# A change to a kernel

A Trainium2 kernel in raw Bass. Each change is traced through the code before it is run; then its result is given, and at the end why.

## The inputs

From the reference program:

~~~python
kernel_name = 'mk_seq_preln_d4_jaxref_r8_8ac91a'
~~~

The reference program's inputs, by name, type and shape:

~~~text
L0_attn_x: float32 [1, 2048, 128]
L0_attn_ln1_g: float32 [128]
L0_attn_ln1_b: float32 [128]
L0_attn_in_proj_w: float32 [128, 512]
L0_attn_conv_w: float32 [256, 1, 4]
L0_attn_conv_b: float32 [256]
L0_attn_x_proj_w: float32 [256, 40]
L0_attn_dt_proj_w: float32 [8, 256]
L0_attn_dt_proj_b: float32 [256]
L0_attn_A_log: float32 [256, 16]
L0_attn_D: float32 [256]
L0_attn_out_proj_w: float32 [256, 128]
L0_attn_ln2_g: float32 [128]
L0_attn_ln2_b: float32 [128]
L0_attn_ffn_w1: float32 [128, 512]
L0_attn_ffn_b1: float32 [512]
L0_attn_ffn_w2: float32 [512, 128]
L0_attn_ffn_b2: float32 [128]
L0_ffn_gate_w: float32 [128, 8]
L0_ffn_gate_b: float32 [8]
L0_ffn_w1: float32 [8, 128, 512]
L0_ffn_b1: float32 [8, 512]
L0_ffn_w2: float32 [8, 512, 128]
L0_ffn_b2: float32 [8, 128]
L1_attn_Wq: float32 [128, 128]
L1_attn_bq: float32 [128]
L1_attn_Wk: float32 [128, 128]
L1_attn_bk: float32 [128]
L1_attn_Wv: float32 [128, 128]
L1_attn_bv: float32 [128]
L1_attn_gamma: float32 [1]
L1_ffn_router_w: float32 [8, 128]
L1_ffn_w_gate: float32 [8, 128, 512]
L1_ffn_w_up: float32 [8, 128, 512]
L1_ffn_w_down: float32 [8, 512, 128]
L2_attn_Wq: float32 [128, 128]
L2_attn_bq: float32 [128]
L2_attn_Wk: float32 [128, 128]
L2_attn_bk: float32 [128]
L2_attn_Wv: float32 [128, 128]
L2_attn_bv: float32 [128]
L2_attn_Wo: float32 [128, 128]
L2_attn_bo: float32 [128]
L2_ffn_gate_w: float32 [128, 8]
L2_ffn_gate_b: float32 [8]
L2_ffn_w1: float32 [8, 128, 128]
L2_ffn_b1: float32 [8, 128]
L2_ffn_w2: float32 [8, 128, 128]
L2_ffn_b2: float32 [8, 128]
L2_ffn_w3: float32 [8, 128, 128]
L2_ffn_b3: float32 [8, 128]
L3_attn_w_qkv: float32 [128, 384]
L3_attn_w_o: float32 [128, 128]
L3_ffn_w1_w: float32 [512, 128]
L3_ffn_w1_s: float32 [512]
L3_ffn_w2_w: float32 [512, 128]
L3_ffn_w2_s: float32 [512]
L3_ffn_h1_w: float32 [512, 512]
L3_ffn_h1_s: float32 [512]
L3_ffn_h2_w: float32 [512, 512]
L3_ffn_h2_s: float32 [512]
L3_ffn_w3_w: float32 [128, 512]
L3_ffn_w3_s: float32 [128]
~~~

## The kernel

This version passes the check below. Parts that the changes do not touch are left out, as marked.

~~~python
from collections import namedtuple
from contextlib import ExitStack, contextmanager
import concourse.bass as bass
from concourse import mybir
F32 = mybir.dt.float32
BF16 = mybir.dt.bfloat16
U32 = mybir.dt.uint32
ALU = mybir.AluOpType
ACT = mybir.ActivationFunctionType
AX = mybir.AxisListType
ENGINE = mybir.EngineType
EVERY_ENGINE = [ENGINE.PE, ENGINE.Activation, ENGINE.Pool, ENGINE.DVE, ENGINE.SP]
P = 128
# ... lines 14 to 19 left out
class Core:
    def __init__(self, nc, ctx, t):
        self.nc, self.ctx, self.t = nc, ctx, t
        self.N = t["x"].shape[0]
        self.T = self.N // P
        self.C = self.T // CT
# ... lines 26 to 28 left out
        self.X = self.sb("X", [P, self.T, P])
# ... lines 30 to 51 left out
        ROWS = (self.E * self.T + self.E) * P
# ... lines 53 to 71 left out
    def fill(self, sp):
        sp.wait_ge(self.made_blank, 1)
        E, REGION = self.E, self.REGION
        for n in ("moe0", "moe1"):
            for e in range(E):
                rows = self.slots[n][e * REGION:(e + 1) * REGION].rearrange("(b p) r -> p b r", p=P)
                sp.dma_start(rows, self.blank[:, e, None, :].to_broadcast([P, REGION // P, self.ROW])).then_inc(self.filled, 16)
# ... lines 79 to 89 left out
    def sb(self, name, shape, dt=F32, ctx=None):
        return (ctx or self.ctx).enter_context(self.nc.sbuf_tensor(name, shape, dt))
    def sem(self, name):
        handle = self.nc.alloc_semaphore(name=name)
        self.part_sems.append(handle)
        return handle
# ... lines 96 to 102 left out
    def norm_stats(self, h, X=None):
        v = self.nc.vector
        X = self.X if X is None else X
# ... lines 106 to 116 left out
    def norm_rows(self, L0, c, X=None, keep=None):
        v = self.nc.vector
        X = self.X if X is None else X
# ... lines 120 to 129 left out
    def norm_vector(self, L0, X=None, keep=None):
# ... lines 131 to 210 left out
def mamba(k, r):
    nc, t, N, C, T = k.nc, k.t, k.N, k.C, k.T
# ... lines 213 to 215 left out
    R = t["dt_proj_w"].shape[0]
# ... lines 217 to 220 left out
    BC = 2 * NS
# ... lines 222 to 224 left out
    sb = lambda name, shape, dt=F32: k.sb(name, shape, dt, tmp)
# ... lines 226 to 230 left out
    with tmp:
# ... lines 232 to 350 left out
        def project_gpsimd(pool):
# ... lines 352 to 357 left out
            g.affine_select(out=k.ident[:], in_=k.ident[:], compare_op=ALU.not_equal, fill=1.0, base=0,
                            pattern=[[-1, P]], channel_multiplier=1).then_inc(c_id, 1)
# ... lines 360 to 373 left out
            def select(part):
                g.affine_select(out=chosen[:], in_=chosen[:], compare_op=ALU.not_equal, fill=1.0, base=-32 * part,
                                pattern=[[-1, BC]], channel_multiplier=1).then_inc(m_sel, 1)
                pool.wait_ge(m_sel, part)
            def add_bias(c):
                pool.wait_ge(s_xo, c + 1)
                xt = k.X[:, tiles_of(c), :]
                g.tensor_tensor(xt, xt, w2b[:, None, :].to_broadcast([P, CT, P]), ALU.add).then_inc(s_xb, 1)
# ... lines 382 to 389 left out
            g.iota(k.each[:], pattern=[[1, k.E]], base=0, channel_multiplier=0, **exact)
            g.iota(k.first_row[:], pattern=[[k.REGION, k.E]], base=0, channel_multiplier=0, **exact)
            g.iota(k.step[:], pattern=[[1, k.step.shape[1]]], base=0, channel_multiplier=0, **exact)
            g.iota(k.token[:], pattern=[[k.N, 2], [1, T]], base=0, channel_multiplier=T)
            pool.wait_ge(c_more, 1)
            g.affine_select(out=k.tri[:], in_=k.tri[:], compare_op=ALU.is_gt, fill=0.0, base=0, pattern=[[1, P]],
                            channel_multiplier=-1)
            g.iota(k.blank[:, :, P].bitcast(U32), pattern=[[P, 2 * k.E]], base=2 * k.N, channel_multiplier=1)\
# ... lines 398 to 407 left out
            for c in range(2, C):
                pool.wait_ge(s_xop, c - 1)
                xt = k.X[:, tiles_of(c), :]
                g.tensor_tensor(xt, xt, w2b[:, None, :].to_broadcast([P, CT, P]), ALU.add).then_inc(s_xb, 1)
        def project_vector(dve):
# ... lines 413 to 473 left out
            v.tensor_tensor(taps_w[:, :, 0:P], bank[4][:].rearrange("p (k d) -> p k d", d=P),
                            inw[:, None, 0:P].to_broadcast([P, KC, P]), ALU.mult).then_inc(s_tw, 1)
# ... lines 476 to 575 left out
        def project_scalar(act):
# ... lines 577 to 580 left out
            def spread_sel(a, b):
                act.wait_ge(m_sel, 3)
                nc.scalar.activation(sel[:, a:b, :], chosen[:, a:b, None].to_broadcast([P, b - a, P]), ACT.Copy)\
# ... lines 584 to 642 left out
        def scan_sync(sp):
            k.fill(sp)
# ... lines 645 to 816 left out
        def scan_vector(dve, first_rest):
# ... lines 818 to 826 left out
            for u in range(U):
# ... lines 828 to 836 left out
                v.tensor_tensor(dBx[:, u % 2, :, 0:w], dtx[:, :, c * CW:c * CW + w],
                                b_bank[:, None, 0:w].to_broadcast([P, H, w]), ALU.mult).then_inc(q_dBx, 1)
# ... lines 839 to 909 left out
        def scan_gpsimd(pool):
# ... lines 911 to 927 left out
            def rest_of_dBx(u):
# ... lines 929 to 931 left out
                g.tensor_tensor(dBx[:, u % 2, :, WD:CW], dtx[:, :, c * CW + WD:(c + 1) * CW],
                                Bs[:, u % 2, None, :].to_broadcast([P, H, CW - WD]), ALU.mult).then_inc(q_rest, 1)
            for u in range(U):
# ... lines 935 to 937 left out
                g.tensor_tensor(hC[:, u % 2], h[:, u % 2], Cs[:, u % 2, None, :].to_broadcast([P, H, CW]),
# ... lines 939 to 994 left out
class Routing:
    def __init__(self, k, name, gated):
        t, C, T, E = k.t, k.C, k.T, k.E
        self.k, self.name, self.gated = k, name, gated
        self.tmp = ExitStack()
        sb = lambda n, shape, dt=F32: k.sb(f"{name}_{n}", shape, dt, self.tmp)
        kept = k.part_sems
        k.part_sems = []
        sem = lambda n: k.sem(f"{name}_r_{n}")
# ... lines 1004 to 1010 left out
        self.here, self.before = sb("here", [P, C, E]), sb("before", [P, C + 1, E], BF16)
# ... lines 1012 to 1092 left out
    def ranks(self, pe, c):
# ... lines 1094 to 1100 left out
        k.nc.tensor.matmul(dst.rearrange("p (t e) -> p t e", e=E), k.onesb[:],
                           self.before[:, c, None, :].to_broadcast([P, CT, E]), start=False, stop=False)
# ... lines 1103 to 1109 left out
    def choose(self, dve, c):
# ... lines 1111 to 1117 left out
        else:
            step(v.tensor_tensor(self.lg[:, of(c)], logits, self.gb[:, None, :].to_broadcast([P, CT, E]), ALU.add))
# ... lines 1120 to 1127 left out
        for j in range(2):
            last = v.tensor_tensor(self.pick[j][:, of(c)], self.tf[:, of(c), j][:, :, None].to_broadcast([P, CT, E]),
                                   k.each[:, None, :].to_broadcast([P, CT, E]), ALU.is_equal)
# ... lines 1131 to 1135 left out
    def slots_of(self, dve, c):
# ... lines 1137 to 1143 left out
        step(v.tensor_tensor(self.rank[:, of(c)], ranks, k.first_row[:, None, :].to_broadcast([P, CT, E]), ALU.add))
# ... lines 1145 to 1166 left out
def experts(k, r, early, first):
    nc, t, C, T, E = k.nc, k.t, k.C, k.T, k.E
# ... lines 1169 to 1172 left out
    NT = 2 * T + E - 1
# ... lines 1174 to 1176 left out
    sb = lambda n, shape, dt=F32: k.sb(f"{name}_{n}", shape, dt, tmp)
    sem = lambda n: k.sem(f"{name}_{n}")
# ... lines 1179 to 1181 left out
    with tmp:
# ... lines 1183 to 1192 left out
        who, gone, left, base = (sb(n, [P, NT]) for n in ("who", "gone", "left", "base"))
# ... lines 1194 to 1235 left out
        with nc.Block() as block:
# ... lines 1237 to 1365 left out
            def _(dve):
# ... lines 1367 to 1373 left out
                every = lambda a, m: a[:, None, :].to_broadcast([P, m, E])
# ... lines 1375 to 1384 left out
                per_tile = lambda a: a[:, :, None].to_broadcast([P, E, T])
                step(v.tensor_copy(total[:], bank[5][:, 0:E]))
                step(v.tensor_scalar(base[:, 0:T], k.step[:, 0:T], float(P), None, ALU.mult))
                step(v.tensor_tensor(over[:], per_tile(total), base[:, None, 0:T].to_broadcast([P, E, T]), ALU.is_gt))
# ... lines 1389 to 1393 left out
                step(v.tensor_tensor(past[:], every(ends, NT), at[:, :, None].to_broadcast([P, NT, E]), ALU.is_le))
# ... lines 1395 to 1399 left out
                step(v.scalar_tensor_tensor(out=base[:], in0=who[:], scalar=float(k.REGION), in1=left[:], op0=ALU.mult,
# ... lines 1401 to 1403 left out
                v.tensor_copy(basei[:], base[:]).then_inc(s_table, 1)
# ... lines 1405 to 1412 left out
                def inner(i):
# ... lines 1414 to 1420 left out
                    else:
                        bias = ba[:, bass.ds(experts_of[i], 1), :].rearrange("p o f -> p (o f)")
                        wait(dve, s_hT, i - 1)
                        v.tensor_tensor(tiles_of(h1[:, i % 2, :]), tiles_of(bank[1 + i % 2][:]),
                                        bias[:, :, None].to_broadcast([P, FB, P]), ALU.add).then_inc(s_h1, 1)
# ... lines 1426 to 1463 left out
def linear(k, r):
    nc, t, C, T = k.nc, k.t, k.C, k.T
# ... lines 1466 to 1468 left out
    sb = lambda n, shape, dt=F32: k.sb("lin_" + n, shape, dt, tmp)
    sem = lambda n: k.sem("lin_" + n)
    with tmp:
# ... lines 1472 to 1486 left out
        with nc.Block() as block:
# ... lines 1488 to 1558 left out
            def _(dve):
# ... lines 1560 to 1606 left out
                def add_bias(c):
                    v.tensor_tensor(tiles_of(c), tiles_of(c), bank[5][:, None, 0:P].to_broadcast([P, CT, P]), ALU.add)\
# ... lines 1609 to 1625 left out
def deep(k, norm, window):
    nc, t, C, T, E = k.nc, k.t, k.C, k.T, k.E
    L0, bank = norm.L0, k.bank
    RING, ROWS, PROBS, COMB, PICK = 16, 6, 8, 11, 22
# ... lines 1630 to 1632 left out
    sb = lambda n, shape, dt=F32: k.sb("deep_" + n, shape, dt, tmp)
    sem = lambda n: k.sem("deep_" + n)
    units = E * C
    with tmp:
# ... lines 1637 to 1657 left out
        s_lg, s_lge, s_mx, s_ex, s_sc, s_pt, s_top, s_cb, s_ct, s_cte = (
# ... lines 1659 to 1766 left out
        def scalar(act):
# ... lines 1768 to 1773 left out
            def exponentials():
                act.wait_ge(s_mx, 2)
                nc.scalar.activation(lg[:], lg[:], ACT.Exp, bias=mx[:], accum_out=sm[:]).then_inc(s_ex, 1)
# ... lines 1777 to 1818 left out
        def vector(dve, after_add):
# ... lines 1820 to 1831 left out
            dve.wait_ge(s_ex, 1)
# ... lines 1833 to 1842 left out
            wide = lambda a: a[:, :, None].to_broadcast([P, T, E])
# ... lines 1844 to 1846 left out
            every = k.each[:, None, :].to_broadcast([P, T, E])
# ... lines 1848 to 1852 left out
            three = lambda a: a[:, :, None, :].to_broadcast([P, T, 3, E])
# ... lines 1854 to 1871 left out
                ins.then_inc(s_vs, 1)
                dve.wait_ge(s_vs, m)
            dve.wait_ge(s_v, units)
            at = lambda a: v3[:, a * E:(a + 1) * E]
            vstep(v_.tensor_reduce(v[:], vc[:], AX.X, ALU.add))
            vstep(v_.tensor_copy(at(0), v[:]))
            vstep(v_.tensor_tensor(vrest[0][:], v[:], at(0), ALU.subtract))
            vstep(v_.tensor_copy(at(1), vrest[0][:]))
            vstep(v_.tensor_tensor(vrest[1][:], vrest[0][:], at(1), ALU.subtract))
            vstep(v_.tensor_copy(at(2), vrest[1][:]))
            dve.wait_ge(s_vt, 1)
            v_.tensor_copy(v3T[0:PARTS3, :], bank[0][:].bitcast(BF16)[0:PARTS3, 0:P]).then_inc(s_vte, 1)
            for c in range(C):
                dve.wait_ge(s_o, c + 1)
                xt = k.X[:, c * CT:(c + 1) * CT, :]
                v_.tensor_tensor(xt, bank[(1 + c) % C][:].rearrange("p (i d) -> p i d", i=CT), xt, ALU.add).then_inc(s_x, 1)
                after_add(dve, c, s_x)
        yield Engines(sync, gpsimd, tensor, scalar, vector), (s_x, C)
class Mixer:
    HEADS, HD = 16, P // 16
    G, R, RV, SLOTS, CONST, WINDOW = 8, 5, 7, 8, 6, 64
    SCALE = float(P // 16) ** -0.5
    def __init__(self, k, name, windowed):
        self.k, self.name, self.windowed, self.tmp, self.sems = k, name, windowed, ExitStack(), []
        HEADS, HD, SLOTS = self.HEADS, self.HD, self.SLOTS
        self.masked = 0
        self.BW = self.WINDOW if windowed else P
        self.HW = self.BW + P
        self.MW = self.HW if windowed else P
        sb = lambda n, shape, dt=F32: k.sb(f"{name}_{n}", shape, dt, self.tmp)
        self.wqkv = sb("wqkv", [P, 3 * P])
        self.bqkv = None if windowed else sb("bqkv", [P, 3 * P])
        self.wo = sb("wo", [P, P])
        self.bo = None if windowed else sb("bo", [P, P])
# ... lines 1906 to 1912 stand in the diff
        self.mp = sb("mp", [P, HEADS, SLOTS, HD], BF16)
        self.V = sb("V", [P, self.RV, HEADS, 32])
        self.kT = sb("kT", [P, self.R, self.G, 2, P], BF16)
        self.norm2max = None if windowed else sb("norm2max", [P, 2 * HEADS])
        self.lw, self.s_zero, self.s_fixed, self.s_mask, self.s_scaled = (
            self.sem(n) for n in ("weights", "zeroed", "columns", "masks", "scaled"))
    def sem(self, name):
        handle = self.k.nc.alloc_semaphore(name=f"{self.name}_{name}")
        self.sems.append(handle)
        return handle
    def load(self, sp):
        t, name = self.k.t, self.name
        if self.windowed:
            loads = [(self.wqkv[:], t[name + "_wqkv"]), (self.cs[:], t["rotary"].rearrange("(t p) a d -> p t a d", p=P))]
        else:
            spread = lambda n: t[f"{name}_{n}"].partition_broadcast(P)
            loads = [(self.wqkv[:, a * P:(a + 1) * P], t[f"{name}_w{n}"]) for a, n in enumerate("qkv")]
            loads += [(self.bqkv[:, a * P:(a + 1) * P], spread(f"b{n}")) for a, n in enumerate("qkv")]
            loads.append((self.bo[:], spread("bo")))
        loads.append((self.wo[:], t[name + "_wo"]))
        for dst, src in loads:
            sp.dma_start(dst, src).then_inc(self.lw, 16)
        self.loads = 16 * len(loads)
    LOADS = {True: 48, False: 128}
    def scale(self, e):
        e.wait_ge(self.lw, self.LOADS[self.windowed])
        for a in [self.wqkv] + ([] if self.windowed else [self.bqkv]):
            last = e.tensor_scalar(a[:, 0:P], a[:, 0:P], self.SCALE, None, ALU.mult)
        last.then_inc(self.s_scaled, 1)
    def zeros(self, e):
        for a in [self.mp] + self.qp + self.kp:
            e.memset(a[:], 0.0)
            yield
        for r in range(self.RV):
            e.memset(self.V[:, r], 0.0)
            yield
        for r in range(self.R):
            for half in (slice(0, 4), slice(4, 8)):
                last = e.memset(self.kT[:, r, half], 0.0)
                if half.start == 0 or r < self.R - 1:
                    yield
        if not self.windowed:
            last = e.memset(self.norm2max[:], 0.0)
        last.then_inc(self.s_zero, 1)
        yield
        e.wait_ge(self.s_zero, 1)
        C = self.CONST
        e.memset(self.V[:, :, :, self.HD], 1.0)
        for i in range(2):
            e.memset(self.kp[i][:, :, C, 0:3], 1.0)
            if not self.windowed:
                e.memset(self.kp[i][:, :, C, 4], 1.0)
                e.memset(self.qp[i][:, :, C, 5], 1.0)
                e.memset(self.qp[i][:, :, C, 6 + i], 1.0)
                e.memset(self.kp[i][:, :, C, 7 - i], -float(P))
            last = e.memset(self.qp[i][:, :, C, 3], 1.0)
        last.then_inc(self.s_fixed, 1)
        yield
        self.scale(e)
        yield
    def made(self, pool, ins):
        self.masked += 1
        ins.then_inc(self.s_mask, 1)
        pool.wait_ge(self.s_mask, self.masked)
    def masks(self, pool):
        g = self.k.nc.gpsimd
        windowed, BW, HW, MW = self.windowed, self.BW, self.HW, self.MW
        def mask(dst, sign, parts):
            at = 0
            for width, base in (parts if windowed else parts[1:]):
                out = self.maskf[:, :, at:at + width]
                at += width
                pat = lambda f: [[0, 2], [-f * sign, width]]
                self.made(pool, g.memset(out, 0.0))
                self.made(pool, g.affine_select(out=out, in_=out, compare_op=ALU.is_ge, fill=MASKED, base=base,
                                                pattern=pat(1), channel_multiplier=sign))
                if windowed:
                    self.made(pool, g.affine_select(out=out, in_=out, compare_op=ALU.is_ge, fill=MASKED,
                                                    base=self.WINDOW - base, pattern=pat(-1), channel_multiplier=-sign))
                yield
            if dst is self.q_mask:
                if not windowed:
                    self.made(pool, g.memset(dst[:, 0:BW], 0.0))
                self.made(pool, g.tensor_copy(dst[:, HW - MW:HW], self.maskf[:, 0, :]))
            else:
# ... lines 1998 to 2005 stand in the diff
            yield
    def columns(self, pool):
        g = self.k.nc.gpsimd
        pool.wait_ge(self.s_zero, 1)
        for u in range(2):
            before = self.kT[:, self.R - 1, :, u, :]
            self.made(pool, g.affine_select(out=before, in_=before, compare_op=ALU.not_equal, fill=MASKED,
                                            base=-(64 * u + self.CONST * self.HD + 3), pattern=[[0, self.G], [0, P]],
                                            channel_multiplier=1))
            yield
        if not self.windowed:
            wide = lambda a: a[:, :, None].to_broadcast([P, self.HEADS, 1])
            for i in range(2):
# ... lines 2019 to 2025 stand in the diff
        engine.wait_ge(self.s_scaled, 1)
@contextmanager
def softmax_mixer(k, m, norm, ahead=None):
    nc, t, C, T = k.nc, k.t, k.C, k.T
    bank, name, windowed = k.bank, m.name, m.windowed
    HEADS, HD, G, R, RV, SLOTS, CONST = m.HEADS, m.HD, m.G, m.R, m.RV, m.SLOTS, m.CONST
    BW, HW, MW = m.BW, m.HW, m.MW
    wqkv, bqkv, wo, bo, cs = m.wqkv, m.bqkv, m.wo, m.bo, m.cs
    q_mask, k_mask, qp, kp, mp, V, kT, norm2max = m.q_mask, m.k_mask, m.qp, m.kp, m.mp, m.V, m.kT, m.norm2max
    OWN = 2
    tmp = ExitStack()
    sb = lambda n, shape, dt=F32: k.sb(f"{name}_{n}", shape, dt, tmp)
    sem = lambda n: k.sem(f"{name}_{n}")
    with tmp:
        raw = sb("raw", [P, 2, 3 * P])
        rot = [sb(f"rot{i}", [P, 4, 2 * HEADS, HD // 2]) for i in range(OWN + 1)] if windowed else None
        turned = [sb(f"turned{i}", [P, 2, HEADS, HD]) for i in range(OWN + 1)] if windowed else None
        left_pool = sb("left", [P, 2, 2, HEADS, HD])
        mx = sb("mx", [P, 2, HEADS])
        mleft = sb("mleft", [P, 2, HEADS])
        qT = sb("qT", [P, 3, G, P], BF16)
        q2 = sb("q2", [P, 2, G, P], BF16)
        pb = sb("pb", [P, 4, 2 * HW])
        osb = sb("osb", [P, 4, P])
        rec = sb("rec", [P, HEADS])
        on = sb("on", [P, HEADS, HD])
        onT = sb("onT", [P, P])
        square = None if windowed else sb("square", [P, 2, HEADS, HD])
        norm2 = None if windowed else sb("norm2", [P, 2 * HEADS])
        X0 = None if windowed else sb("X0", [P, T, P])
        own = pb[:].rearrange("p b w -> p (b w)")[:, 0:OWN * 4 * P].rearrange("p (i n a h d) -> p i n a h d", i=OWN, n=2, a=2,
                                                                            h=HEADS)
        left = [own[:, 0], own[:, 1], left_pool]
        bf16_bank = lambda b: bank[b][:].bitcast(BF16)
        heads_of = lambda a: a.rearrange("p (h d) -> p h d", d=HD)
        who = lambda y: min(y, OWN)
        qk_of = lambda y: (turned[who(y)][:] if windowed else
                           raw[:, y % 2, 0:2 * P].rearrange("p (a h d) -> p a h d", a=2, d=HD))
# ... lines 2064 to 2069 stand in the diff
        s_osb, s_t4, s_rec, s_on, s_t1, s_onT, s_pr, s_x, s_nm, s_x0 = (
            sem(n) for n in ("osb", "to_q", "rec", "on", "to_d", "onT", "proj", "x", "norm2", "X0"))
        def wait(engine, sem, count):
            if count > 0:
                engine.wait_ge(sem, count)
        def rotated(engine, y, half):
            engine.wait_ge(*((s_rot_v, 2 * y + half) if y < OWN else (s_rot_p, 2 * (y - OWN) + half)))
        def parted(engine, y, steps):
            engine.wait_ge(*((s_sp_v, 4 * y + steps) if y < OWN else (s_sp_p, 4 * (y - OWN) + steps)))
        if ahead:
            ahead.added = s_x
        inside = lambda y: 0 <= y < T
        FIRST = -2
        EARLY = FIRST + 5
        only_here = ExitStack()
        below = k.sb(name + "_below", [P, HEADS, HW], BF16, only_here)
        qkv_bank = lambda y: bank[2 + y] if y < EARLY else bank[6]
        def sync(sp):
            pass
        def qkv(pe, y):
            pe.wait_ge(k.ln_ev, norm.L0 + y // CT + 1)
            if y >= EARLY:
                wait(pe, s_raw, y)
                wait(pe, s_qT, min(y - 1, T))
            nc.tensor.matmul(qkv_bank(y)[:, 0:3 * P], k.xnT[:, y * P:(y + 1) * P], wqkv[:], start=True, stop=True)\
                .then_inc(s_qkv, 1)
        def turn(pe, y, src, n, done):
            parted(pe, y, 4)
            for g in range(G):
                last = nc.tensor.transpose(bf16_bank(n)[:, g * P:(g + 1) * P],
                                           src[y % 2][:, 2 * g:2 * g + 2].rearrange("p h s d -> p (h s d)"),
                                           k.identb[:])
            last.then_inc(done, 1)
        def turn_q(pe, y):
            if y >= EARLY - 1:
                wait(pe, s_raw, min(y + 2, T))
            wait(pe, s_qT, y)
            turn(pe, y, qp, 6, s_tq)
        def turn_k(pe, y):
            wait(pe, s_q2, y - 2)
            turn(pe, y, kp, 5, s_tk)
        def turn_maxima(pe, y):
            pe.wait_ge(s_mp, 5 * y + 5)
            pe.wait_ge(s_kT, 2 * min(y + 3, T))
            for g in range(G):
                last = nc.tensor.transpose(bf16_bank(5)[:, g * P:(g + 1) * P],
                                           mp[:, 2 * g:2 * g + 2].rearrange("p h s d -> p (h s d)"), k.identb[:])
            last.then_inc(s_mt, 1)
        def masked(out):
            dst = out[:, 0:2 * HW].rearrange("p (j q) -> p j q", j=2)[:, :, HW - MW:HW]
            nc.tensor.matmul(dst, k.identb[:], k_mask[:], start=True, stop=False, skip_group_check=True)
        def first_pass(pe, y, g):
            if g == 0:
                pe.wait_ge(s_qT, y + 1)
                pe.wait_ge(s_kT, 2 * (y + 1))
            wait(pe, s_mx, y * G + (g - 1))
            out = bank[g % 2]
            both = out[:, 0:2 * HW].rearrange("p (j q) -> p j q", j=2)
            for s, (a, b) in enumerate(((0, BW), (BW, HW))):
                last = nc.tensor.matmul(both[:, :, a:b], qT[:, y % 3, g, :], kT[:, (y - 1 + s) % R, g, :, P - (b - a):P],
                                        start=(s == 0), stop=(s == 1), skip_group_check=True)
            last.then_inc(s_s, 1)
        def second_pass(pe, y, g):
            if g == 0:
                if y == 0:
                    pe.wait_ge(s_raw, EARLY)
# ... lines 2136 to 2153 stand in the diff
                    last = nc.tensor.matmul(bank[4][32 * u:32 * u + 32, m * P:m * P + b - a],
                                            V[:, (y - 1 + s) % RV, 4 * m + u, :],
                                            pb[:, g % 4, j * HW + a:j * HW + b],
                                            start=(s == 1), stop=(s == 0), skip_group_check=True)
            last.then_inc(s_pv, 1)
        def to_queries(pe, y):
            pe.wait_ge(s_osb, y + 1)
            wait(pe, s_x, y)
            for m in range(4):
                last = nc.tensor.transpose(bank[7][:, m * P:(m + 1) * P], osb[:, m, :], k.ident[:])
            last.then_inc(s_t4, 1)
        def to_features(pe, y):
            pe.wait_ge(s_on, y + 1)
            nc.tensor.transpose(bank[7][:, 0:P], on[:].rearrange("p h d -> p (h d)"), k.ident[:]).then_inc(s_t1, 1)
        def project(pe, y):
            pe.wait_ge(s_onT, y + 1)
            nc.tensor.matmul(bank[7][:, P:2 * P], onT[:], wo[:], start=True, stop=True).then_inc(s_pr, 1)
        def tensor(pe):
            m.ready(pe)
            norm.turn(pe, 0, bank[7])
            for y in range(EARLY):
                qkv(pe, y)
            turn_q(pe, 0)
            turn_k(pe, 0)
            turn_q(pe, 1)
            for y in range(FIRST, T + 2):
                if 1 <= y + 3 < C:
                    norm.turn(pe, y + 3, bank[7])
                for w in range(G):
                    if inside(y):
                        second_pass(pe, y, w)
                    if inside(y + 2):
                        first_pass(pe, y + 2, w)
                    if w == 0 and inside(y - 2):
                        project(pe, y - 2)
                    if w == 1 and inside(y + 3):
                        turn_k(pe, y + 3)
                    if w == 1 and inside(y - 1):
                        values(pe, y - 1, 3)
                    if w == 3 and inside(y + 5):
                        qkv(pe, y + 5)
                    if w in (3, 5, 7) and inside(y):
                        values(pe, y, (w - 3) // 2)
                    if w == 4 and inside(y - 1):
                        to_queries(pe, y - 1)
                    if w == 5 and inside(y + 1):
                        turn_maxima(pe, y + 1)
                    if w == 6 and inside(y - 1):
                        to_features(pe, y - 1)
                    if w == 7 and inside(y + 4):
# ... lines 2204 to 2212 left out
        def high_parts(act, y):
# ... lines 2214 to 2220 left out
            wide = lambda a: a[:, :, None, :].to_broadcast([P, HEADS, 3, HD])
            nc.scalar.activation(qp[y % 2][:, :, 2:5, :], wide(qk[:, 0]), ACT.Copy)
            nc.scalar.activation(kp[y % 2][:, :, 0:3, :], wide(qk[:, 1]), ACT.Copy).then_inc(s_hi, 1)
# ... lines 2224 to 2227 left out
        def take_qT(act, y):
            act.wait_ge(s_tq, y + 1)
            wait(act, s_s, G * (y - 2))
            wait(act, s_q2, y - 2)
            nc.scalar.activation(qT[:, y % 3].rearrange("p g q -> p (g q)"), bf16_bank(6), ACT.Copy).then_inc(s_qT, 1)
        def take_kT(act, y, u):
            act.wait_ge(s_tk, y + 1)
            wait(act, s_t, G * (y - R + 2))
            rows = slice(64 * u, 64 * u + 64)
            nc.scalar.activation(kT[rows, y % R, :, u, :], bf16_bank(5)[rows, :].rearrange("p (g q) -> p g q", g=G),
                                 ACT.Copy).then_inc(s_kT, 1)
        def weights(act, y, w):
            n = y * G + w
            wait(act, s_pv, (n - 4) // 2 + 1)
            act.wait_ge(s_t, n + 1)
            nc.scalar.activation(pb[:, w % 4, :], bank[2 + w % 2][:, 0:2 * HW], ACT.Exp).then_inc(s_ex, 1)
# ... lines 2244 to 2247 left out
        def scalar(act):
# ... lines 2249 to 2265 left out
            for y in range(FIRST, T + 1):
                if 1 <= y + 3 < C:
                    norm.take(act, y + 3, bank[7])
                for w in range(G):
                    if inside(y):
                        weights(act, y, w)
                    if w == 0 and inside(y + 3):
                        take_qT(act, y + 3)
                    if w == 2 and inside(y - 1) and not windowed:
                        copy_values(act, y - 1)
                    if w in (first_k, first_k + 1) and inside(y + 3):
                        take_kT(act, y + 3, w - first_k)
                    if w == 4 and windowed and inside(y + 5):
                        take_raw(act, y + 5)
                    if w == 5 and inside(y + 5):
                        take_V(act, y + 5)
                    if w == (7 if windowed else 6) and inside(y + 5):
# ... lines 2283 to 2293 left out
        def maximum(dve, y, g):
            dve.wait_ge(s_s, y * G + (g + 1))
            if g == 0:
                wait(dve, s_mp, 5 * (y - 1))
            for j in range(2):
                last = nc.vector.tensor_tensor_reduce(out=below[:, 2 * g + j, :], in0=bank[g % 2][:, j * HW:(j + 1) * HW], in1=q_mask[:],
# ... lines 2300 to 2302 left out
        def lengths(pool, y):
            g = nc.gpsimd
            pool.wait_ge(s_raw, y + 1)
            wait(pool, s_longest, y)
            g.tensor_tensor(square[:], qk_of(y), qk_of(y), ALU.mult).then_inc(s_nm, 1)
            pool.wait_ge(s_nm, 4 * y + 1)
            g.tensor_tensor(square[:, :, :, 0:4], square[:, :, :, 0:4], square[:, :, :, 4:8], ALU.add).then_inc(s_nm, 1)
            pool.wait_ge(s_nm, 4 * y + 2)
            g.tensor_tensor(square[:, :, :, 0:2], square[:, :, :, 0:2], square[:, :, :, 2:4], ALU.add).then_inc(s_nm, 1)
            pool.wait_ge(s_nm, 4 * y + 3)
            ends = square[:].rearrange("p a h d -> p (a h) d")
            g.tensor_tensor(norm2[:], ends[:, :, 0], ends[:, :, 1], ALU.add).then_inc(s_nm, 1)
# ... lines 2315 to 2318 left out
        def split_maxima(dve, y, n):
            v = nc.vector
            at = lambda n: mp[:, :, CONST, n]
            if n == 0:
                dve.wait_ge(s_mx, y * G + G)
# ... lines 2324 to 2336 left out
        def maxima_onto_q(dve, y):
            dve.wait_ge(s_mt, y + 1)
            wait(dve, s_t, G * (y - 1))
            flat = lambda a: a.rearrange("p g q -> p (g q)")
            nc.vector.tensor_tensor(flat(q2[:, y % 2]), flat(qT[:, y % 3]), bf16_bank(5), ALU.add).then_inc(s_q2, 1)
# ... lines 2342 to 2345 left out
        def normalise(dve, y):
# ... lines 2347 to 2351 left out
            nc.vector.tensor_tensor(on[:], cols[:, :, 0:HD], rec[:, :, None].to_broadcast([P, HEADS, HD]), ALU.mult)\
# ... lines 2353 to 2357 left out
        def add(dve, y):
            dve.wait_ge(s_pr, y + 1)
            base = k.X if windowed else X0
            if y == 0 and not windowed:
                dve.wait_ge(s_x0, 1)
            nc.vector.tensor_tensor(k.X[:, y, :], bank[7][:, P:2 * P], base[:, y, :], ALU.add).then_inc(s_x, 1)
        def rotate(engine, e, y):
            engine.wait_ge(s_raw, y + 1)
            if y > OWN:
                engine.wait_ge(s_hi, y)
            done, n = (s_rot_v, 2 * y) if y < OWN else (s_rot_p, 2 * (y - OWN))
            mine, to = rot[who(y)], turned[who(y)][:].rearrange("p a h (d e) -> p e (a h) d", e=2)
            pairs = raw[:, y % 2, 0:2 * P].rearrange("p (h d e) -> p h d e", d=HD // 2, e=2)
            for i, (x, a) in enumerate(((0, 0), (1, 1), (1, 0), (0, 1))):
                f = cs[:, y, a, None, :].to_broadcast([P, 2 * HEADS, HD // 2])
                last = e.tensor_tensor(mine[:, i], pairs[:, :, :, x], f, ALU.mult)
            last.then_inc(done, 1)
            engine.wait_ge(done, n + 1)
            e.tensor_tensor(to[:, 0], mine[:, 0], mine[:, 1], ALU.subtract)
            e.tensor_tensor(to[:, 1], mine[:, 2], mine[:, 3], ALU.add).then_inc(done, 1)
            engine.wait_ge(done, n + 2)
        def split(engine, e, y):
            engine.wait_ge(s_hi, y + 1)
            done, n = (s_sp_v, y) if y < OWN else (s_sp_p, y - OWN)
            split_in_parts(k, engine, n, qk_of(y), qp[y % 2], kp[y % 2], left[who(y)], done, first=False, e=e)
# ... lines 2383 to 2391 left out
        def vector(dve):
# ... lines 2393 to 2397 left out
            for y in range(OWN):
                if windowed:
                    rotate(dve, v, y)
                else:
                    add_bias(dve, y)
            for y in range(OWN):
                split(dve, v, y)
                if not windowed and y == 0:
                    add_bias(dve, 2)
            if not windowed:
                longest(dve, 0)
            norm.rows(dve, 1)
            for y in range(FIRST, T + 2):
                if 1 <= y + 4 < C:
                    norm.rows(dve, y + 4)
                bias = not windowed and inside(y + 5)
                for w in range(G):
                    if inside(y + 2):
                        maximum(dve, y + 2, w)
                    if w == 0 and inside(y + 1):
                        split_maxima(dve, y + 1, 0)
                    if w < 4 and inside(y + 1):
                        split_maxima(dve, y + 1, w + 1)
                    if w == 1 and inside(y - 2):
                        add(dve, y - 2)
                    if w == 2 and inside(y - 1) and windowed:
                        take_values(dve, y - 1)
                    if w == 4 and bias:
                        add_bias(dve, y + 5)
                    if w == 5 and inside(y - 1):
                        normalise(dve, y - 1)
                    if w == 6 and inside(y + 1):
                        maxima_onto_q(dve, y + 1)
                    if w == 6 and not windowed and inside(y + 3):
                        longest(dve, y + 3)
                    if w == 7 and inside(y - 1):
# ... lines 2434 to 2456 stand in the diff
            bound = float(((P + 1 - EXP_IS_ZERO) / 2.0) ** 2)
            flag = k.blank[0:1, 5, 0:1].bitcast(U32)
            small, both = sb("small", [P, 2]), sb("both", [1, 4])
            s_f = sem("flag")
            with nc.Block() as block:
                @block.vector
                def _(dve):
                    v = nc.vector
                    v.tensor_reduce(small[:], norm2max[:].rearrange("p (a h) -> p a h", a=2), AX.X, ALU.max)\
                        .then_inc(s_f, 1)
                    dve.wait_ge(s_f, 2)
                    v.tensor_reduce(both[:, 0:2], bank[0][0:1, 0:2 * P].rearrange("p (a q) -> p a q", a=2), AX.X,
                                    ALU.max).then_inc(s_f, 1)
                    dve.wait_ge(s_f, 3)
                    v.tensor_tensor(both[:, 2:3], both[:, 0:1], both[:, 1:2], ALU.mult).then_inc(s_f, 1)
                    dve.wait_ge(s_f, 4)
                    v.tensor_scalar(both[:, 3:4], both[:, 2:3], bound, None, ALU.is_le).then_inc(s_f, 1)
                    dve.wait_ge(s_f, 5)
                    v.tensor_copy(flag, both[:, 3:4])
                @block.tensor
                def _(pe):
                    pe.wait_ge(s_f, 1)
                    for a in range(2):
                        last = nc.tensor.matmul(bank[0][0:1, a * P:(a + 1) * P], small[:, a:a + 1], k.ident[:],
                                                start=True, stop=True)
                    last.then_inc(s_f, 1)
            band_is_enough = nc.values_load(flag, engines=EVERY_ENGINE, min_val=0, max_val=1,
                                            skip_runtime_bounds_check_because="a comparison's result, zero or one")
            with nc.If(band_is_enough == 0):
                nc.all_engine_barrier()
                kept, k.part_sems = k.part_sems, []
                all_keys(k, name, dict(wqkv=wqkv, bqkv=bqkv, wo=wo, qk=raw[:, 0, 0:2 * P], left=left_pool, qp=qp[0], kp=kp[0],
                                       mp=mp, mx=mx[:, 0], mleft=mleft, V=V[:, 0], ks=kT[:, 0, :, 0, :], qs=qT[:, 0],
                                       q2=q2[:, 0], osb=osb, rec=rec, on=on, onT=onT, X0=X0, pb=pb), tmp)
                k.end_part()
                k.part_sems = kept
def split_in_parts(k, pool, y, qk, qp, kp, left, s_sp, first=True, e=None):
    g = e or k.nc.gpsimd
    HEADS, HD = qk.shape[2], qk.shape[3]
    count = 5 if first else 4
    wide = lambda a, n: a[:, :, None, :].to_broadcast([P, HEADS, n, HD])
# ... lines 2498 to 2500 left out
    for n, (qs, ks) in enumerate((high, middle, low)):
        if n or first:
            for a, (lo, hi, by), dst in ((0, qs, qp), (1, ks, kp)):
# ... lines 2504 to 2509 left out
        g.tensor_tensor(rest[:, 0], src[:, 0], qp[:, :, taken[n][0], :], ALU.subtract)
        g.tensor_tensor(rest[:, 1], src[:, 1], kp[:, :, taken[n][1], :], ALU.subtract).then_inc(s_sp, 1)
        k.wait_alone(pool, s_sp, count * y + 2 * n + count - 3)
        src = rest
def all_keys(k, name, b, tmp):
    nc, T, bank = k.nc, k.T, k.bank
    HEADS, HD = 16, P // 16
    G, ROWS = HEADS // 2, 6 * HD + 4
    unit = lambda n: [2 * (4 * (n // 2) + m) + n % 2 for m in range(4)]
    sb = lambda n, shape, dt=F32: k.sb(f"{name}_all_{n}", shape, dt, tmp)
    sem = lambda n: k.sem(f"{name}_all_{n}")
    kT, qT = sb("kT", [P, T, G * P], BF16), sb("qT", [P, T, G * P], BF16)
    V = sb("V", [P, T, HEADS, HD])
# ... lines 2523 to 2525 left out
    pb = b["pb"]
# ... lines 2527 to 2531 left out
    (s_bi, s_xs, s_qkv, s_raw, s_sp, s_kt, s_qt, s_ev, s_ks, s_s, s_tm, s_mx, s_mp, s_mt, s_q2, s_kv, s_t, s_ex, s_pv,
     s_osb, s_t4, s_rec, s_on, s_t1, s_onT, s_pr, s_x) = (
        sem(n) for n in ("bias", "xs", "qkv", "raw", "split", "kt", "qt", "ev", "ks", "s", "tile_max", "mx", "mp", "mt",
                         "q2", "kv", "t", "ex", "pv", "osb", "to_q", "rec", "on", "to_d", "onT", "proj", "x"))
    with nc.Block() as block:
        @block.tensor
        def _(pe):
            with pe.Fori(0, T) as y:
# ... lines 2540 to 2544 left out
                for n, src, done in ((5, b["kp"], s_kt), (6, b["qp"], s_qt)):
                    for g in range(G):
# ... lines 2547 to 2566 left out
        def _(pool):
# ... lines 2568 to 2575 left out
            for near, far, sign in ((near_q, far_q, 1), (near_k, far_k, -1)):
                step(g.iota(near[:], pattern=[[0, 4], [sign, P]], base=0, channel_multiplier=-sign,
                            allow_small_or_imprecise_dtypes=True))
                step(g.iota(far[:], pattern=[[-P, 2 * T - 1], [0, P]], base=P * (T - 1), channel_multiplier=0,
                            allow_small_or_imprecise_dtypes=True))
                step(g.memset(far[:, 0:T - 1, :], MASKED))
                step(g.affine_select(out=far[:, T - 1, :], in_=far[:, T - 1, :], compare_op=ALU.is_ge, fill=MASKED,
                                     base=0, pattern=[[-sign, P]], channel_multiplier=sign))
            with pool.Fori(0, T) as y:
                k.wait_alone(pool, s_raw, y + 1)
                split_in_parts(k, pool, y, qk, b["qp"], b["kp"], b["left"], s_sp)
    with nc.Block() as block:
        def scores(near, far, y, z, n, operands, done):
            nc.tensor.matmul(bank[n][:], k.identb[:], near[:], start=True, stop=False, skip_group_check=True)
            for m, h in enumerate(unit(n)):
# ... lines 2591 to 2593 left out
                nc.tensor.matmul(dst, k.identb[:], far[:, bass.ds(y - z + (T - 1), 1), :], start=False, stop=False,
                                 skip_group_check=True)
                last = nc.tensor.matmul(dst, lhsT, rhs, start=False, stop=(m == 3), skip_group_check=True)
            last.then_inc(done, 1)
        @block.tensor
        def _(pe):
            with pe.Fori(0, T) as y:
# ... lines 2601 to 2605 left out
                for g in range(G):
# ... lines 2607 to 2611 left out
                nc.tensor.matmul(bank[4][:], k.identb[:], zeros[:], start=True, stop=False, skip_group_check=True)
                with pe.Fori(0, T) as z:
                    pe.wait_ge(s_kv, y * T + (z + 1))
                    for n in range(4):
                        scores(near_k, far_k, y, z, n, (b["ks"], b["q2"]), s_t)
                    pe.wait_ge(s_ex, 4 * (y * T + (z + 1)))
                    for n in range(4):
                        for m, h in enumerate(unit(n)):
                            last = nc.tensor.matmul(bank[4][32 * (h % 4):32 * (h % 4) + 32, (h // 4) * P:(h // 4 + 1) * P],
                                                    b["V"][:, h, :], pb[:, n, m * P:(m + 1) * P],
                                                    start=False, stop=(n == 3 and m == 3), skip_group_check=True)
# ... lines 2623 to 2633 left out
        def _(act):
            copy = lambda dst, src: nc.scalar.activation(dst, src, ACT.Copy)
            with act.Fori(0, T) as y:
                with act.Fori(0, T) as z:
# ... lines 2638 to 2640 left out
                    copy(b["ks"], kT[:, bass.ds(z, 1)].rearrange("p o (g q) -> p (o g) q", g=G)).then_inc(s_ks, 1)
                k.wait_alone(act, s_q2, y + 1)
                with act.Fori(0, T) as z:
                    k.wait_alone(act, s_pv, y * T + (z + 1))
                    copy(b["ks"], kT[:, bass.ds(z, 1)].rearrange("p o (g q) -> p (o g) q", g=G))
                    copy(b["V"][:, :, 0:HD], V[:, bass.ds(z, 1)].rearrange("p o h d -> p (o h) d")).then_inc(s_kv, 1)
                    for n in range(4):
                        act.wait_ge(s_t, 4 * (y * T + z) + (n + 1))
                        nc.scalar.activation(pb[:, n, :], bank[n][:], ACT.Exp).then_inc(s_ex, 1)
        @block.vector
        def _(dve):
# ... lines 2652 to 2655 left out
            with dve.Fori(0, T) as y:
# ... lines 2657 to 2682 left out
                v.tensor_tensor(flat(b["q2"]), flat(b["qs"]), bf16_bank(5), ALU.add).then_inc(s_q2, 1)
# ... lines 2684 to 2689 left out
                v.tensor_tensor(b["on"][:], cols[:, :, 0:HD], b["rec"][:, :, None].to_broadcast([P, HEADS, HD]),
# ... lines 2691 to 2694 left out
                v.tensor_tensor(k.X[:, bass.ds(y, 1), :], bank[7][:, P:2 * P].rearrange("p (o q) -> p o q", o=1),
                                b["X0"][:, bass.ds(y, 1), :], ALU.add).then_inc(s_x, 1)
class LastFeedForward:
# ... lines 2698 to 2703 left out
        sb = lambda n, shape, dt=F32: k.sb("f3_" + n, shape, dt, tmp)
        sem = lambda n: k.sem("f3_" + n)
# ... lines 2706 to 2721 left out
    ROWS = {(15, 0): 0, (15, 3): 1, (15, 6): 2}
# ... lines 2723 to 2775 left out
        k, FB, bank, C = self.k, self.FB, self.k.bank, self.k.C
# ... lines 2777 to 2817 left out
        k, FB, bank, C = self.k, self.FB, self.k.bank, self.k.C
# ... lines 2819 to 2838 left out
    def vector(self, dve):
        k, FB, bank, C = self.k, self.FB, self.k.bank, self.k.C
        v = k.nc.vector
        for it in range(C // 2):
# ... lines 2843 to 2859 left out
            for b in range(2):
                for h in range(CT // 2):
# ... lines 2862 to 2866 left out
                    v.tensor_tensor(two, bank[2 * b + h][:, 0:2 * P].rearrange("p (i d) -> p i d", i=2),
                                    self.s3[:, None, :].to_broadcast([P, 2, P]), ALU.mult).then_inc(self.s_ys, 1)
# ... lines 2869 to 2971 left out
def rotary_table(np, n, half, base=10000.0):
    inv = (np.float32(1.0) / np.float32(base) ** (np.arange(half, dtype=np.float32) / np.float32(half)))
    angle = np.arange(n, dtype=np.float32)[:, None] * inv.astype(np.float32)[None, :]
    return np.ascontiguousarray(np.stack([np.cos(angle), np.sin(angle)], axis=1).astype(np.float32))
def kernel(**inputs):
    import numpy as np
    import concourse.bacc as bacc
    from concourse.bass_utils import run_bass_kernel_spmd as run
# ... lines 2980 to 2993 left out
~~~

## The check

Each version is built for the chip and then run in the instruction-level simulator with its race detector on. The run must end, and the outputs must be finite and agree with the reference within bounds. A version can fail by a data race, a semaphore race, a deadlock, NaN or inf, wrong values, a read of memory that it has not written, or a refusal by the build. The simulator fills memory that was never written with NaN and refuses most reads of bytes that still belong to an earlier tile.

## Change 1, to the kernel above

~~~diff
--- before.py
+++ after.py
@@ -1906,7 +1906,7 @@
         self.cs = sb("cs", [P, k.T, 2, HD // 2]) if windowed else None
         self.maskf = sb("maskf", [P, 2, self.MW])
         self.q_mask = sb("q_mask", [P, self.HW], BF16)
-        self.k_mask = sb("k_mask", [P, 2, self.MW], BF16)
+        self.k_mask = sb("k_mask", [P, 2, self.MW], BF16) if windowed else None
         self.place = None if windowed else sb("place", [P, 2])
         self.qp = [sb(f"qp{i}", [P, HEADS, SLOTS, HD], BF16) for i in range(2)]
         self.kp = [sb(f"kp{i}", [P, HEADS, SLOTS, HD], BF16) for i in range(2)]
@@ -1998,8 +1998,9 @@
                 self.made(pool, g.tensor_copy(dst[:], self.maskf[:]))
             yield
         yield from mask(self.q_mask, 1, ((BW, BW), (P, 0)))
-        yield from mask(self.k_mask, -1, ((BW, P), (P, 0)))
-        if not windowed:
+        if windowed:
+            yield from mask(self.k_mask, -1, ((BW, P), (P, 0)))
+        else:
             for a, sign in ((0, 1), (1, -1)):
                 self.made(pool, g.iota(self.place[:, a:a + 1], pattern=[[0, 1]], base=0, channel_multiplier=sign,
                                        allow_small_or_imprecise_dtypes=True))
@@ -2019,7 +2020,7 @@
                 self.made(pool, g.tensor_copy(self.qp[i][:, :, self.CONST, 4:5], wide(self.place[:, 1:2])))
                 self.made(pool, g.tensor_copy(self.kp[i][:, :, self.CONST, 5:6], wide(self.place[:, 0:1])))
                 yield
-    MASKS = {True: 16, False: 15}
+    MASKS = {True: 16, False: 12}
     def ready(self, engine):
         engine.wait_ge(self.s_fixed, 1)
         engine.wait_ge(self.s_mask, self.MASKS[self.windowed])
@@ -2064,6 +2065,7 @@
         s_qkv, s_raw, s_hi, s_V, s_tq, s_tk, s_qT, s_kT = (
             sem(n) for n in ("qkv", "raw", "high", "V", "turn_q", "turn_k", "qT", "kT"))
         s_longest = sem("longest")
+        s_low = None if windowed else sem("future_cleared")
         s_rot_v, s_rot_p, s_sp_v, s_sp_p = (sem(n) for n in ("rot_vector", "rot_pool", "split_vector", "split_pool"))
         s_s, s_mx, s_mp, s_mt, s_q2, s_t, s_ex, s_pv = (
             sem(n) for n in ("s", "mx", "mp", "mt", "q2", "t", "ex", "pv"))
@@ -2136,18 +2138,19 @@
                 pe.wait_ge(s_q2, y + 1)
             wait(pe, s_ex, y * G + (g - 1))
             out = bank[2 + g % 2]
-            masked(out)
+            if windowed:
+                masked(out)
             for j in range(2):
                 for s, (a, b) in enumerate(((0, BW), (BW, HW))):
                     last = nc.tensor.matmul(out[:, j * HW + a:j * HW + b], kT[:, (y - 1 + s) % R, g, j, :],
-                                            q2[:, y % 2, g, 0:b - a], start=False, stop=(j == 1 and s == 1),
-                                            skip_group_check=True)
+                                            q2[:, y % 2, g, 0:b - a], start=(not windowed and j == 0 and s == 0),
+                                            stop=(j == 1 and s == 1), skip_group_check=True)
             last.then_inc(s_t, 1)
         def values(pe, y, m):
             if m == 0:
                 pe.wait_ge(s_V, y + 1)
                 wait(pe, s_osb, y)
-            pe.wait_ge(s_ex, y * G + 2 * m + 2)
+            pe.wait_ge(s_ex if windowed else s_low, y * G + 2 * m + 2)
             for s, (a, b) in ((1, (BW, HW)), (0, (0, BW))):
                 for u in range(4):
                     g, j = 2 * m + u // 2, u % 2
@@ -2434,23 +2437,35 @@
                         take_features(dve, y - 1)
                     if ahead:
                         ahead.vector_step(dve, y, w)
+        def clear_future(pool, y, w):
+            pool.wait_ge(s_ex, y * G + w + 1)
+            own_keys = pb[:, w % 4, :].rearrange("p (j q) -> p j q", j=2)[:, :, BW:HW]
+            nc.gpsimd.affine_select(out=own_keys, in_=own_keys, compare_op=ALU.is_ge, fill=0.0, base=0,
+                                    pattern=[[0, 2], [1, P]], channel_multiplier=-1).then_inc(s_low, 1)
         def gpsimd(pool):
             norm.power(pool, 0)
             norm.power(pool, 1)
             m.ready(pool)
-            if not windowed:
+            if windowed:
+                for y in range(OWN, T):
+                    rotate(pool, nc.gpsimd, y)
+                    split(pool, nc.gpsimd, y)
+            else:
                 lengths(pool, 0)
-            for y in range(OWN, T):
-                if windowed:
-                    rotate(pool, nc.gpsimd, y)
-                split(pool, nc.gpsimd, y)
-                if not windowed:
-                    lengths(pool, y - 1)
-                if y == 4 and not windowed:
-                    nc.gpsimd.tensor_tensor(X0[:], k.X[:], bo[:, None, :].to_broadcast([P, T, P]), ALU.add)\
-                        .then_inc(s_x0, 1)
-            if not windowed:
-                lengths(pool, T - 1)
+                split(pool, nc.gpsimd, OWN)
+                lengths(pool, 1)
+                split(pool, nc.gpsimd, OWN + 1)
+                lengths(pool, 2)
+                for y in range(T):
+                    for w in range(G):
+                        if w == 2 and inside(y + 4):
+                            split(pool, nc.gpsimd, y + 4)
+                        if w == 4 and inside(y + 3):
+                            lengths(pool, y + 3)
+                        clear_future(pool, y, w)
+                    if y == 0:
+                        nc.gpsimd.tensor_tensor(X0[:], k.X[:], bo[:, None, :].to_broadcast([P, T, P]), ALU.add)\
+                            .then_inc(s_x0, 1)
         yield Engines(sync, gpsimd, tensor, scalar, vector), vector_head
         only_here.close()
         if not windowed:
~~~

### Trace

1. The diff, hunk by hunk.
- `k_mask` becomes None when not windowed.
- `masks` builds the key mask only when windowed.
- `MASKS[False]` goes from 15 to 12.
- A new semaphore `s_low` is allocated when not windowed.
- `second_pass` drops `masked(out)` when not windowed and sets `start` on j=0, s=0. It touches banks 2 and 3.
- `values` waits on `s_low` instead of `s_ex`.
- A new Pool `affine_select` works in place on `pb[:, w % 4]`. The Pool loop is reordered and the `X0` add moves to after the y=0 clears.

2. Does 12 match the `made` calls? For q there is one part (memset and select, 2), then a memset and a copy, so 4. The two iotas give 6. `columns` adds 2, giving 8, and two copies for each of two buffers give 12. The removed k part was memset, select and copy, 3, and 15 - 3 = 12. The windowed count is q 6+1, k 6+1, columns 2, which is 16 and unchanged. Every `made` waits for its own count, so the constant is right.

3. Who still reads `k_mask`? The printed uses are the unpacking of `m.k_mask`, which accepts None, and `masked`, now called only when windowed. `mask(self.q_mask, ...)` tests `dst is self.q_mask`, which stays true. The dictionary passed to `all_keys` has no key mask.

4. PSUM bits in `second_pass`. Not windowed, BW=128 and HW=256, so the four outputs cover columns 0:128, 128:256, 256:384 and 384:512, exactly one 2 KiB bank on 128 partitions. The first matmul starts and clears the bank's bits. The other three have `start=False`, fall on cleared bits and overwrite. The Trainium skill's PSUM page states this rule: clear over the bank, overwrite where the bit is clear. The four pieces are disjoint, so no stale sum joins. The bank is reused after `wait(pe, s_ex, y * G + (g - 1))`, which covers the Exp read two groups earlier.

5. Geometry of the clear. `pb` partitions are keys and free columns are j, then queries. Columns BW:HW come from s=1, the own tile. The predicate is `q - p >= 0`, keep; otherwise 0.0. That keeps key ≤ query in both j halves. `pb` is fp32 SBUF, legal for Pool. For y=0 the previous tile is slot R-1=4, whose constant row is MASKED through `columns`, so its weights are still 0.

6. Ordering on `pb`. Clear n waits `s_ex >= n+1`. `values(y, m)` waits `s_low >= 8y+2m+2`, so both groups are cleared. Exp for n waits `s_pv >= (n-4)//2+1`: for n=4 that is 1, the values of groups 0 and 1; slot 0's old clear precedes that through `s_low`. For n=8 it is 3, groups 4 and 5. Each Q7 core works through successive Pool instructions in order, and each increment needs all eight cores, so the count reaches n only with clears 0..n-1 done. No race remains here.

7. Can the new Pool order deadlock? The order of splits and lengths is L0, S2, L1, S3, L2, S4, L3, ..., the same as before, with clears added.
- First trip, y=0: clears 0 and 1, then `split(4)`, which needs `s_hi >= 5`. The scalar loop's w=6 slot at y=-1, with its `inside(y+5)` guard, appears to supply it; that body is left out.
- `lengths(3)` before clear 4 needs `s_longest >= 3`: `longest(2)` runs on Vector at y=-1, w=6.
- PE at w=3 takes `values(0,0)`, needing clear 1. At w=5 `values(0,1)` needs clear 3, after S4 only. At w=7 `values(0,2)` needs clear 5, after L3.
- Middle trip, y=5: PE `turn_k(8)` at w=1 needs split 8, issued by Pool at y=4, w=2. `longest(8)` on Vector at w=6 needs lengths 8, before Pool's clear 4. That clear follows Exp (5,3), whose PE predecessor `first_pass(7,2)` needs only the Vector maximum of w=1.
- Last trip, y=T-1: both guards are false, and the clears need only Exp. All tiles 4..T-1 are split and 3..T-1 measured.
The waits inside `add_bias` are left out, but the relative order they saw is kept. No cycle shows.

8. `X0` after clear 7 of y=0: `add(dve, 0)` runs at Vector y=2, w=1 and waits `s_x0 >= 1` before it writes `k.X`. Pool reads `k.X` before that, and Pool's y=0 trip does not depend on Vector y=2. This closes.

9. What does Exp see now where the mask used to stand? Slots of the constant row: `kp[..4]=1` with `qp[..4]=place[:,1]`, which is -p of the query. `qp[..5]=1` with `kp[..5]=place[:,0]`, which is +p of the key. Same-parity tiles meet no -P term, since `qp[i]` has its 1 at slot 6+i and `kp[i]` its -128 at 7-i. So an own-tile score is q·k + p_key - p_query. For key 127 and query 0 the term is +127.

10. Does the subtracted maximum absorb it? The maximum uses `q_mask`, which still hides future keys, so for query 0 it covers only its own key and, for y>0, the previous tile with -128+p_key, at most -1. The maximum is therefore about |q||k| at most. The printed bound is `((P + 1 - EXP_IS_ZERO) / 2.0) ** 2`; its use shows the band path expects |q||k| to be small. With products near 10, the argument is about 127 - 20 = 107. fp32 exp overflows above about 88.7, so `pb` receives +inf at many future positions, on each group of each tile. Formerly the MASKED term made these zeros.

11. Does the infinity reach the output? If the select picks, it becomes 0.0 before `values` reads it, and the sums are right. If the select is formed with a product, inf·0 gives NaN. The Trainium skill does not say which. Either way, the ACTIVATE writes inf into SBUF on the way, an event that the old code never produced.

12. Weighing. Counts, bits, geometry, semaphores and Pool order all hold. The riskiest new fact is Exp on unmasked future scores with a slope of one per position, which overflows on every schedule before the clear runs. The forecast is a non-finite value met at the first `weights` calls; the remaining way to pass is that only outputs are examined and the select truly replaces.

Verdict before the run: it produces NaN or inf (chance of passing: 36 in 100).

### Result

The version produced NaN or inf.

~~~text
NonfiniteError: dt.float32@bank2_set:[[512, 128], [1, 512]]_acted has 1542 nonfinite elements, 2.3529052734375%
~~~

## Trying a fix

Steps 9 and 10 found this: `weights` applies Exp to `bank[2]` before `clear_future`. The message's 1542 of 128 × 512 elements (2.35%) fit two own-tile halves with key-minus-query gaps from about 89 upward. A repair must lower the second-pass scores uniformly.

~~~diff
--- before.py
+++ after.py
@@ -1959,4 +1959,6 @@
         C = self.CONST
         e.memset(self.V[:, :, :, self.HD], 1.0)
+        if not self.windowed:
+            e.memset(self.mp[:, :, C, 4], -float(P // 2))
         for i in range(2):
             e.memset(self.kp[i][:, :, C, 0:3], 1.0)
~~~

Slot 4 of `mp` meets the 1.0 in `kp` only through `q2`, so every second-pass score drops by 64 and the maxima stay unshifted. `-p - 64` is exact in bf16. Future arguments fall near 63 plus small products; visible peaks become about e^-64, which the ones column of `V` normalises away. Weights below roughly e^-23 of the peak may vanish. The remaining risks are a left-out write to slot 4 and a hidden ordering fault. Chance of passing: 80 in 100.

The patched version passed the check.

The run confirms that lower scores stop the overflow for these inputs; the patched version was not run on a chip. The patch cures the fault here and gives up range for small weights. "must lower the second-pass scores uniformly" is too strong: lowering future scores alone would do. "every second-pass score drops by 64" is false: for y=0 the previous tile's `kT` slot holds no 1.0. "Future arguments fall near 63" holds only for the widest gap: gaps of 1 to 127 give about -63 to 63, plus the products. `all_keys` is also given `mp`; whether its scores use slot 4 rests on left-out lines. An Exp bias in `weights` is another place.

## Why change 1 failed

The deciding rule is fp32 range, enforced by a check on the activation's own result: a weight that is cleared later must still be finite when Exp writes it. Before the change, `masked(out)` put MASKED on future keys ahead of the Exp, so the position slope there could not matter. Whether a chip would output wrong numbers is open (not run): that depends on whether the select discards an infinity.

The trace in hindsight. Steps 9 and 10 decided it. Step 7 is loose in "That clear follows Exp (5,3)": clear 4 waits for Exp (5,4), `s_ex` at 45; `lengths(8)` sits behind clear 3, which follows Exp (5,3). Step 7 is false in "needs only the Vector maximum of w=1": `first_pass(7, 2)` waits for `s_mx` at 7 * 8 + 1 = 57, which is likely the maximum of w=0, since the increment is left out. Its conclusion is unaffected, since that maximum comes earlier still. The counts 12, 15 and 16 of step 2 and the waits of step 6 recount correctly, and the patched version met no race or deadlock. "With products near 10" in step 10 was a guess: the message's count fits the slope almost alone. The `add_bias` waits in step 7 were left out. The message settles the doubt in step 12 about intermediates: the activation's result is checked. The select's treatment of infinity in step 11 stays open, because the patched version gave it finite values.

To carry over. When a mask applied before an Exp is replaced by a clear after it, bound the largest unmasked argument, position terms included, against a maximum that excludes those positions.
